# A change to a kernel

A Trainium2 kernel in raw Bass. Each change is traced through the code before it is run; then its result is given, and at the end why.

## The inputs

From the reference program:

~~~python
kernel_name = 'mk_xattn_seq_d1_seqx_r4_ef9d15'
~~~

The reference program's inputs, by name, type and shape:

~~~text
x: float32 [4, 512, 512]
ctx_2048: float32 [4, 64, 512]
L0_xattn_ln1_scale: float32 [512]
L0_xattn_ln1_offset: float32 [512]
L0_xattn_wq1: float32 [512, 2048]
L0_xattn_bq1: float32 [2048]
L0_xattn_wk1: float32 [512, 2048]
L0_xattn_bk1: float32 [2048]
L0_xattn_wv1: float32 [512, 2048]
L0_xattn_bv1: float32 [2048]
L0_xattn_wo1: float32 [2048, 512]
L0_xattn_bo1: float32 [512]
L0_xattn_bias_k1: float32 [1, 1, 16, 128]
L0_xattn_bias_v1: float32 [1, 1, 16, 128]
L0_xattn_ln2_scale: float32 [512]
L0_xattn_ln2_offset: float32 [512]
L0_xattn_wq2: float32 [512, 2048]
L0_xattn_bq2: float32 [2048]
L0_xattn_wk2: float32 [512, 2048]
L0_xattn_bk2: float32 [2048]
L0_xattn_wv2: float32 [512, 2048]
L0_xattn_bv2: float32 [2048]
L0_xattn_wo2: float32 [2048, 512]
L0_xattn_bo2: float32 [512]
L0_xattn_bias_k2: float32 [1, 1, 16, 128]
L0_xattn_bias_v2: float32 [1, 1, 16, 128]
L0_xattn_ln_mlp_scale: float32 [512]
L0_xattn_ln_mlp_offset: float32 [512]
L0_xattn_w_fc1: float32 [512, 2048]
L0_xattn_b_fc1: float32 [2048]
L0_xattn_w_fc2: float32 [2048, 512]
L0_xattn_b_fc2: float32 [512]
~~~

## The kernel

This version passes the check below. Parts that the changes do not touch are left out, as marked.

~~~python
import concourse.bass as bass
from concourse import mybir
from contextlib import ExitStack
F32 = mybir.dt.float32
F16 = mybir.dt.float16
U32 = mybir.dt.uint32
ALU = mybir.AluOpType
ACT = mybir.ActivationFunctionType
AX = mybir.AxisListType
RMAX = bass.bass_isa.ReduceOp.max
P = 128
B, Q, S, D, H, K, F = 4, 512, 64, 512, 16, 128, 2048
LAYERS = 2
C = D // P
TPB = Q // P
T = B * TPB
HS = H * S
BS = B * S
J = H // 2
G = 2
GH = H // G
FC = F // P
BLK = 512
EPS = 1e-5
QK_SCALE = float(K) ** -0.5
TOP = 2.0 ** 14
XTOP = 2.0 ** 11
LN_MAX = 23.0
EXP_MASK = 0x7F800000
WPARTS = 4
WB = FC // WPARTS
MLP_AHEAD = 3
W1_AT, W1_OUT = 8, 6
W2_AT, W2_OUT = 2, 0
VW_BANKS = 6
V_BQ, V_BK, V_BV, V_BIASK, V_BIASV, V_LNS = 0, H, 2 * H, 3 * H, 4 * H, 5 * H
# ... lines 37 to 43 left out
def program(nc, x_d, ctx_d, w_d, vec_d, rows_d, w12_d, y_d):
    with ExitStack() as ctx:
        def sb(name, shape, dt=F32):
            return ctx.enter_context(nc.sbuf_tensor(name, shape, dt))
        def sem(name):
            return ctx.enter_context(nc.semaphore(name))
# ... lines 50 to 57 left out
        hT = sb("hT", [P, 2, 2 * C, P], F16)
        xh = sb("xh", [P, D])
        xs = sb("xs", [P, 2, D], F16)
        crow = sb("crow", [P, D])
        vec = sb("vec", [P, V_ALL])
        kvb = sb("kvb", [P, LAYERS, 2, H])
        bq = sb("bq", [P, H])
        ones = sb("ones", [P, 1])
        neg_half = sb("neg_half", [P, 1])
        stats = sb("stats", [P, 6])
# ... lines 68 to 73 stand in the diff
        tot = sb("tot", [P, 2, H])
        mx = sb("mx", [P, 2, H])
        mw = sb("mw", [P, FC])
        lm = sb("lm", [P, 24])
        gm = sb("gm", [P, 24])
        msc = sb("msc", [P, G, C])
        up = sb("up", [P, 8])
# ... lines 81 to 85 left out
        UP_M, UP_VW, UP_H, UP_W1, UP_W2, UP_G = 0, 2, 3, 4, 5, 6
# ... lines 87 to 90 left out
        mblk = mreg[:].rearrange("p h (u n) -> p (h u) n", u=2)
        mblk16 = mreg[:].rearrange("p h n -> p (h n)").bitcast(F16).rearrange("p (k a n) -> p k a n", a=2, n=BLK)
        v16 = vreg[:].rearrange("p b j n -> p (b j n)").bitcast(F16).rearrange(
            "p (b j a n) -> p b j a n", b=B, j=J, a=2)
        vblk = vreg[:].rearrange("p b j n -> p (b j) n")
        vblk16 = vreg[:].rearrange("p b j n -> p (b j n)").bitcast(F16).rearrange("p (k a n) -> p k a n", a=2, n=BLK)
        cT = ls[:, 0].rearrange("p (c s) -> p c s", c=C)
        look = ls[:, 1].rearrange("p (s n) -> p s n", s=2)
        ctemp = ph[:].rearrange("p a n -> p (a n)").bitcast(F32).rearrange("p (s n) -> p s n", s=2)
        orow = qk_bias[:, 0, GH * S:]
        qk_flat = qk_bias[:].rearrange("p b n -> p (b n)")
# ... lines 102 to 107 stand in the diff
            return mreg[:, h, 0:BLK]
        def wqv_at(h):
# ... lines 110 to 114 left out
        def mlp_rows_at(b):
            flat = vblk16[:, 0:4] if b == 0 else mblk16[:, W2_AT + FC + 4 * (b - 1):W2_AT + FC + 4 * b]
            return flat.rearrange("p k a n -> p (k a n)").rearrange("p (q e t) -> p q e t", q=TPB, e=2 * C)
        pairs = [ctx.enter_context(nc.psum_tensor(f"pair{s}", [P, 2 * BLK], F32)) for s in range(2)]
        kvp = [ctx.enter_context(nc.psum_tensor(f"kvp{s}", [P, BLK], F32)) for s in range(2)]
        acc = [ctx.enter_context(nc.psum_tensor(f"acc{s}", [P, BLK], F32)) for s in range(2)]
# ... lines 121 to 124 left out
        s_row = sem("s_row")
        s_mrow = sem("s_mrow")
        s_x = [sem(f"s_x{b}") for b in range(B)]
        s_wk = [sem(f"s_wk{j}") for j in range(J)]
        s_wq = [sem(f"s_wq{j}") for j in range(J)]
        s_wv = [sem(f"s_wv{j}") for j in range(J)]
        s_wo = [sem(f"s_wo{j}") for j in range(J)]
        s_w1 = [sem(f"s_w1_{k}") for k in range(WPARTS)]
        s_w2 = [sem(f"s_w2_{k}") for k in range(WPARTS)]
        s_look = [sem(f"s_look{k}") for k in range(2)]
        s_hT = [sem(f"s_hT{k}") for k in range(2)]
        s_hm = [sem(f"s_hm{b}") for b in range(B)]
# ... lines 137 to 148 left out
        s_lookmag = sem("s_lookmag")
# ... lines 150 to 154 left out
        s_mhi = sem("s_mhi")
        s_mlo = sem("s_mlo")
# ... lines 157 to 159 left out
        s_crow = sem("s_crow")
# ... lines 161 to 164 left out
        s_bn = sem("s_bn")
        s_mv = sem("s_mv")
# ... lines 167 to 174 stand in the diff
        s_ls = sem("s_ls")
        s_top = sem("s_top")
# ... lines 177 to 185 left out
        s_plo = sem("s_plo")
        s_pv = sem("s_pv")
        s_xc = sem("s_xc")
        s_xr = sem("s_xr")
        s_mlpsc = sem("s_mlpsc")
        s_whi = sem("s_whi")
        s_wlo = sem("s_wlo")
# ... lines 193 to 197 left out
        s_fc2 = sem("s_fc2")
        s_y = sem("s_y")
# ... lines 200 to 217 stand in the diff
        def _(sp):
            x_v = x_d.rearrange("(i p) d -> p i d", p=P)
# ... lines 220 to 222 left out
            def load_wk(l, j):
                sp.dma_start(mreg[:, 2 * j:2 * j + 2, 0:BLK], w_src(l, WK, j)).then_inc(s_wk[j], 16)
# ... lines 225 to 231 stand in the diff
            def load_x(b):
# ... lines 233 to 248 stand in the diff
                    sp.wait_ge(s_pv, n - 1)
                sp.dma_start_transpose(pt_hi[:, n % 2], ph[:, 0]).then_inc(s_pthi[n % 2], 16)
            def turn_lo(n):
                sp.wait_ge(s_plo, n + 1)
                if n >= 1:
                    sp.wait_ge(s_pv, n)
                sp.dma_start_transpose(pt_lo[:], ph[:, 1]).then_inc(s_ptlo, 16)
# ... lines 256 to 264 left out
            load_wq(0, J - 1)
            sp.wait_ge(s_acc0, 1)
            sp.dma_start(crow[0:1, :], rows_d[R_BO:R_BO + 1, :]).then_inc(s_row, 16)
            load_x(0)
            for j in range(J):
# ... lines 270 to 287 stand in the diff
                        turn_rows(base + i + 2)
                    if last:
                        if i == 6:
# ... lines 291 to 311 stand in the diff
                            sp.wait_ge(s_ls, 2 * (base + 2 * TPB))
                            load_orow(l + 1)
                        if i >= 8:
                            load_wk(l + 1, i - 8)
                        if i >= 9:
                            sp.wait_ge(s_pv, base + 2 * TPB)
                            load_wq(l + 1, i - 9)
                if not last:
                    load_wq(l + 1, J - 1)
                    turn_hi(base + T - 1)
                    turn_lo(base + T - 1)
                    sp.wait_ge(s_acc0, l + 2)
                    sp.dma_start(crow[0:1, :], rows_d[R_BO + l + 1:R_BO + l + 2, :]).then_inc(s_row, 16)
                    sp.wait_ge(s_pv, base + T)
                    for j in range(J):
                        load_wo(l + 1, j)
# ... lines 328 to 342 stand in the diff
                    sp.dma_start(y_v[:, i, :], x[:, i, :]).then_inc(s_out, 16)
            sp.wait_ge(s_out, 16 * T)
        @block.gpsimd
        def _(pool):
            g = nc.gpsimd
            g.memset(neg_half[:], -0.5)
            g.memset(ones[:], 1.0).then_inc(s_const, 1)
            def all_max(count, at, cols):
                pool.wait_ge(s_lm, count)
                g.partition_all_reduce(gm[:, at:at + cols], lm[:, at:at + cols], P, RMAX).then_inc(s_gm, 1)
            def rstd_of(n):
                pool.wait_ge(s_mv, n + 1)
                g.tensor_scalar(ve[:], mv[:, 1:2], EPS, XTOP ** -2, ALU.add, ALU.mult).then_inc(s_ve, 1)
                pool.wait_ge(s_ve, n + 1)
                pool.wait_ge(s_const, 1)
                g.tensor_tensor(rstd[:], ve[:], neg_half[:], ALU.pow).then_inc(s_rstd, 1)
# ... lines 359 to 377 stand in the diff
                g.tensor_tensor(v, v, tot[:, n % 2, :].unsqueeze(2).to_broadcast([P, H, S]), ALU.mult).then_inc(s_prob, 1)
            def crow_part(l, h):
                pool.wait_ge(s_wo[h // 2], 16 * (l + 1))
                o = l * V_LAYER + V_BIASV + h
                g.tensor_scalar(ctemp[:, h % 2], wo_at(h), vec[:, o:o + 1], 1.0, ALU.mult, ALU.mult).then_inc(s_ctemp, 1)
                pool.wait_ge(s_ctemp, H * l + h + 1)
                if h:
                    pool.wait_ge(s_csum, H * l + h)
# ... lines 386 to 397 stand in the diff
                    pool.wait_ge(s_xc, base)
                g.memset(crow[:], 0.0).then_inc(s_acc0, 1)
# ... lines 400 to 402 left out
                all_max(3 + 3 * l, gm_layer(l) + 2, 2)
                if l:
# ... lines 405 to 419 stand in the diff
                normalise(base)
                rows_lo(base + 3)
                rstd_of(base + 4)
                normalise(base + 1)
# ... lines 424 to 477 stand in the diff
            def kv_evict(l, phase, j):
                u = pair_no(l, phase, j)
                act.wait_ge(s_kvmm, u + 1)
                for hh in range(2):
                    h = 2 * j + hh
                    dst = v_at(h) if phase else k_at(h)
                    last = a.activation(dst, kvp[j % 2][:, hh * BS:(hh + 1) * BS], ACT.Identity,
                                        bias=kvb[:, l, phase, h:h + 1])
                last.then_inc(s_kv, 1)
            def m_head(l, h):
# ... lines 488 to 491 left out
                a.activation(qk_bias[:, :, h * S:(h + 1) * S], acc[h % 2][:, 0:BS].rearrange("p (b s) -> p b s", b=B),
                             ACT.Copy, scale=QK_SCALE).then_inc(s_qkb, 1)
                act.wait_ge(s_mmm, n + 1)
                act.wait_ge(s_msc, G * l + h // GH + 1)
                for c in range(C):
# ... lines 497 to 518 stand in the diff
                    act.wait_ge(s_vwmm, k + 1 if b == 0 else B * (J * l + j + 1))
                    a.activation(v16[:, b, j, 0], vw_bank[(B * j + b) % VW_BANKS], ACT.Copy,
                                 scale=up[:, UP_VW:UP_VW + 1]).then_inc(s_vhi, 1)
# ... lines 522 to 527 left out
            def probs_hi(n):
                act.wait_ge(s_prob, n + 1)
                if n:
                    act.wait_ge(s_pthi[(n - 1) % 2], 16 * ((n - 1) // 2 + 1))
                a.activation(ph[:, 0], ls[:, n % 2], ACT.Copy, scale=TOP).then_inc(s_phi, 1)
            for l in range(LAYERS):
                base = T * l
                if l == 0:
                    act.wait_ge(s_kvb, 1)
                for j in range(J):
# ... lines 538 to 570 stand in the diff
                for i in range(2, T):
                    probs_hi(base + i - 1)
                    exps(base + i)
# ... lines 574 to 598 stand in the diff
            chained = [0]
            mags = [0]
            def link(instruction):
                chained[0] += 1
                instruction.then_inc(s_dve, 1)
                dve.wait_ge(s_dve, chained[0])
# ... lines 605 to 631 left out
            def m_scale(l, grp):
                at = gm_layer(l) + 2 * grp
                dve.wait_ge(s_gm, 2 + 3 * l + grp)
                link(v.tensor_scalar(bound[:, 0:1], gm[:, at:at + 1], gm[:, at + 1:at + 2], bound[:, 1 + l:2 + l],
                                     ALU.mult, ALU.mult))
                power(bound[:, 0:1], UP_M + grp)
                o = l * V_LAYER + V_LNS
                v.tensor_scalar(msc[:, grp], vec[:, o:o + C], up[:, UP_M + grp:UP_M + grp + 1], None,
                                ALU.mult).then_inc(s_msc, 1)
                dve.wait_ge(s_msc, G * l + grp + 1)
                link(v.tensor_scalar(dn_l[:, grp:grp + 1], dn[:, UP_M + grp:UP_M + grp + 1], QK_SCALE / XTOP, None,
# ... lines 643 to 655 stand in the diff
                                apply_absolute_value=True).then_inc(s_lookmag, 1)
            def row_stats(n):
                if n < T:
                    dve.wait_ge(s_x[n // TPB], 16)
                else:
                    dve.wait_ge(s_xr, n - T + 1)
                v.bn_stats(stats[:], x[:, n % T, :]).then_inc(s_bn, 1)
                dve.wait_ge(s_bn, n + 1)
                v.bn_aggr(mv[:], stats[:]).then_inc(s_mv, 1)
            def norm_rows(n):
                dve.wait_ge(s_rstd, n + 1)
                if n:
# ... lines 668 to 673 stand in the diff
                    dve.wait_ge(s_vhi, k + 1)
                    v.scalar_tensor_tensor(v16[:, b, j, 1], vw_bank[(B * j + b) % VW_BANKS], up[:, UP_VW:UP_VW + 1],
                                           v16[:, b, j, 0], ALU.mult, ALU.subtract).then_inc(s_vlo, 1)
            def tile_top(n):
                slot = n % 2
                b = n % T // TPB
                for grp in range(G):
                    at = slice(grp * BLK, (grp + 1) * BLK)
# ... lines 682 to 704 left out
            def probs_lo(n):
                dve.wait_ge(s_phi, n + 1)
                if n:
                    dve.wait_ge(s_ptlo, 16 * n)
                v.scalar_tensor_tensor(ph[:, 1], ls[:, n % 2], TOP, ph[:, 0], ALU.mult,
                                       ALU.subtract).then_inc(s_plo, 1)
            def tile_out(n):
                dve.wait_ge(s_pv, n + 1)
                dve.wait_ge(s_xc, n + 1)
                v.scalar_tensor_tensor(x[:, n % T, :], acc[n % 2][:], dn_vw[:, 0:1], x[:, n % T, :],
                                       ALU.mult, ALU.add).then_inc(s_xr, 1)
            def w_lo(k):
                landed, src, dst, col = w_block(k)
                dve.wait_ge(s_whi, k + 1)
                v.scalar_tensor_tensor(dst[:, 1], src, up[:, col:col + 1], dst[:, 0], ALU.mult,
                                       ALU.subtract).then_inc(s_wlo, 1)
# ... lines 721 to 734 left out
            for l in range(LAYERS):
                base = T * l
                last_layer = l == LAYERS - 1
                for j in range(J):
                    if l and j == 1:
                        probs_lo(base - 1)
                        tile_out(base - 2)
# ... lines 742 to 745 left out
                    if l and j == 3:
# ... lines 747 to 774 stand in the diff
                dve.wait_ge(s_lookmag, FC * (l + 1))
                at = gm_layer(l) + 4
                v.tensor_reduce(lm[:, at:at + 1], mx[:, 0, 0:J], AX.X, ALU.max)
                v.tensor_reduce(lm[:, at + 1:at + 2], mx[:, 1], AX.X, ALU.max)
# ... lines 779 to 794 stand in the diff
                row_stats(base + 4)
                vw_lo(l, 3)
                tile_sums(base + 1)
# ... lines 798 to 803 stand in the diff
                        norm_rows(base + i + 2)
# ... lines 805 to 828 stand in the diff
                        power(gm[:, gm_layer(l) + 6:gm_layer(l) + 7], col)
                        if last_layer:
                            link(v.tensor_tensor(dn_f[:, 1:2], dn[:, UP_W2:UP_W2 + 1], dn[:, UP_G:UP_G + 1], ALU.mult))
                        else:
                            at = gm_layer(l) + 6
                            link(v.tensor_scalar(bound[:, 4:5], gm[:, at:at + 1], bound[:, 3:4], float(D),
                                                 ALU.mult, ALU.mult))
# ... lines 836 to 868 stand in the diff
        def _(pe):
# ... lines 870 to 882 left out
            def m_head(l, h):
# ... lines 884 to 888 left out
                elif l:
# ... lines 890 to 901 stand in the diff
            def vw_pair(l, j):
                pe.wait_ge(s_wo[j], 16 * (l + 1))
                pe.wait_ge(s_kv, pair_no(l, 1, j) + 1)
                for b in range(B):
                    k = B * j + b
                    if k >= VW_BANKS:
                        pe.wait_ge(s_vlo, B * J * l + k - VW_BANKS + 1)
# ... lines 909 to 914 left out
                    for par in range(2):
                        last = t_.matmul(vw_bank[k % VW_BANKS][par * S:(par + 1) * S, :],
                                         v_at(2 * j + par)[:, b * S:(b + 1) * S], wo_at(2 * j + par),
                                         start=True, stop=True)
                    last.then_inc(s_vwmm, 1)
            def logits(n):
                l, i = divmod(n, T)
                b = i // TPB
# ... lines 923 to 929 stand in the diff
                    pe.wait_ge(s_ls, 2 * (n - 1))
                for grp in range(G):
                    for c in range(C):
                        for half, mhalf in ((0, 0), (0, 1), (1, 0)):
                            last = t_.matmul(pairs[slot][:, grp * BLK:(grp + 1) * BLK], hT[:, slot, half * C + c, :],
# ... lines 935 to 937 left out
            def attend(n):
# ... lines 939 to 947 left out
                for half, vhalves in ((0, (0, 1)), (1, (0,))):
                    if half:
                        pe.wait_ge(s_ptlo, 16 * (n + 1))
                    for j in range(J):
                        for vhalf in vhalves:
                            last = t_.matmul(acc[slot][:], pt_lo[:, j, :] if half else pt_hi[:, slot, j, :],
                                             v16[:, b, j, vhalf], start=(j == 0 and half + vhalf == 0),
                                             stop=(j == J - 1 and half == 1))
                last.then_inc(s_pv, 1)
            def fc1(b, f):
# ... lines 958 to 964 stand in the diff
                for c in range(C):
                    for whalf, half in ((0, 0), (0, 1), (1, 0)):
                        last = t_.matmul(kvp[f % 2][:], w[:, whalf, c * P:(c + 1) * P], rows[:, :, half * C + c, :],
                                         start=(c == 0 and whalf + half == 0), stop=(c == C - 1 and whalf == 1))
                last.then_inc(s_fc1, 1)
# ... lines 970 to 978 stand in the diff
                        pe.wait_ge(s_y, TPB * (b - 1) + q + 1)
                    for half, whalf in ((0, 0), (0, 1), (1, 0)):
                        last = t_.matmul(pairs[q // 2][:, (q % 2) * BLK:(q % 2 + 1) * BLK],
                                         gh[:, f % 2, half, q * P:(q + 1) * P], w[:, whalf],
                                         start=(f == 0 and half + whalf == 0), stop=(f == FC - 1 and half == 1))
                    if f == FC - 1 and q < TPB - 1:
                        last.then_inc(s_fc2t, 1)
                last.then_inc(s_fc2, 1)
            pe.wait_ge(s_const, 1)
            for l in range(LAYERS):
# ... lines 989 to 1003 left out
                pe.wait_ge(s_vlo, B * J * l + 27)
                t_.matmul(acc[0][:], ones[:, 0:1].to_broadcast([P, P]), crow[:], start=True, stop=True).then_inc(s_crowmm, 1)
                for i in range(2, T):
                    logits(base + i)
                    attend(base + i - 2)
# ... lines 1009 to 1025 stand in the diff
    from concourse.bass_utils import run_bass_kernel_spmd
    w = {k.replace("L0_xattn_", ""): np.asarray(v) for k, v in inputs.items()}
# ... lines 1028 to 1056 left out
~~~

## The check

Each version is built for the chip and then run in the instruction-level simulator with its race detector on. The run must end, and the outputs must be finite and agree with the reference within bounds. A version can fail by a data race, a semaphore race, a deadlock, NaN or inf, wrong values, a read of memory that it has not written, or a refusal by the build. The simulator fills memory that was never written with NaN and refuses most reads of bytes that still belong to an earlier tile. The race detector takes semaphore waits and drains, with what follows from them, as order. Queue order serves between TensorE's matmuls and transposes, except in the row-tile case below; on another engine it does not order a compute instruction's write after an earlier compute instruction's read, whatever the distance. It also counts as data races, when nothing orders them, two engines on one PSUM bank and 32-partition quadrant, reads included; two matmuls from different row tiles of one tiling mode into one bank and quadrant; and two Pool instructions in which different Q7 cores both read or both write the same 16 partitions, the cores being counted from each operand's start partition. A wait on an engine's compute instruction covers its earlier compute instructions. Most reads of SBUF or PSUM bytes last written under another tensor's name are refused, padding included.

## Change 1, to the kernel above

~~~diff
--- before.py
+++ after.py
@@ -68,6 +68,10 @@
         mv = sb("mv", [P, 2])
         ve = sb("ve", [P, 1])
         rstd = sb("rstd", [P, 1])
+        stats_m = sb("stats_m", [P, 6])
+        mv_m = sb("mv_m", [P, 2])
+        ve_m = sb("ve_m", [P, 1])
+        rstd_m = sb("rstd_m", [P, 1])
         top = sb("top", [P, 2, H])
         ntop = sb("ntop", [P, 2, H])
         etop = sb("etop", [P, 2, H])
@@ -102,6 +106,10 @@
         g32 = qk_flat[:, 0:2 * Q].rearrange("p (s n) -> p s n", s=2)
         gh = qk_flat[:, 2 * Q:4 * Q].bitcast(F16).rearrange("p (s a n) -> p s a n", s=2, a=2)
         srow_m, orow_m = vblk[:, 4], vblk[:, 5]
+        def xh_m(m):
+            return vblk[:, 6] if m < TPB else xh[:]
+        def xs_m(m):
+            return vblk16[:, 7] if m < TPB else xs[:]
         def k_at(h):
             return mreg[:, h, BLK:BLK + BS]
         def wk_at(h):
@@ -167,8 +175,16 @@
         s_ve = sem("s_ve")
         s_rstd = sem("s_rstd")
         s_xh = sem("s_xh")
-        s_xm = sem("s_xm")
-        s_xa = sem("s_xa")
+        s_mbn = sem("s_mbn")
+        s_mmv = sem("s_mmv")
+        s_mve = sem("s_mve")
+        s_mrstd = sem("s_mrstd")
+        s_mxh = sem("s_mxh")
+        s_mxm = sem("s_mxm")
+        s_mxa = sem("s_mxa")
+        s_mxhi = sem("s_mxhi")
+        s_mxlo = sem("s_mxlo")
+        s_mxc = sem("s_mxc")
         s_xhi = sem("s_xhi")
         s_xlo = sem("s_xlo")
         s_L = sem("s_L")
@@ -200,18 +216,21 @@
         block = ctx.enter_context(nc.Block())
         def pair_no(l, phase, j):
             return 2 * J * l + J * phase + j
-        MLP0 = T * LAYERS
+        ATT = T * LAYERS
         def turned(eng, n):
-            if n < MLP0:
-                eng.wait_ge(s_hT[n % 2], 16 * (n // 2 + 1))
-            else:
-                b, q = divmod(n - MLP0, TPB)
-                eng.wait_ge(s_hm[b], 16 * (q + 1))
+            eng.wait_ge(s_hT[n % 2], 16 * (n // 2 + 1))
+        def turned_m(eng, m):
+            eng.wait_ge(s_hm[m // TPB], 16 * (m % TPB + 1))
+        def w1_no(f):
+            return f if f < MLP_AHEAD else 2 * f - MLP_AHEAD + 1
+        def w2_no(f):
+            return MLP_AHEAD + 2 * f if f <= FC - MLP_AHEAD else FC + f
+        w_order = sorted([(w1_no(f), 0, f) for f in range(FC)] + [(w2_no(f), 1, f) for f in range(FC)])
         def w_block(k):
-            f = k // 2
-            if k % 2 == 0:
-                return s_w1[f // WB], vblk[:, W1_AT + f], vblk16[:, W1_OUT + f], UP_W1
-            return s_w2[f // WB], mblk[:, W2_AT + f], mblk16[:, W2_OUT + f], UP_W2
+            _, second, f = w_order[k]
+            if second:
+                return s_w2[f // WB], mblk[:, W2_AT + f], mblk16[:, W2_OUT + f], UP_W2
+            return s_w1[f // WB], vblk[:, W1_AT + f], vblk16[:, W1_OUT + f], UP_W1
         def late_blocks(f):
             return range(2 * (f + MLP_AHEAD), min(2 * (f + MLP_AHEAD + 1), 2 * FC))
         @block.sync
@@ -225,7 +244,7 @@
             def load_wq(l, j):
                 sp.dma_start(vreg[:, 0:2, j, :], w_src(l, WQ, j)).then_inc(s_wq[j], 16)
             def load_wv(l, j):
-                sp.wait_ge(s_mlo, H * l + 2 * j + 2)
+                sp.wait_ge(s_mlo, 2 * (H * l + 2 * j + 2))
                 sp.dma_start(vreg[:, 0:2, j, :], w_src(l, WV, j)).then_inc(s_wv[j], 16)
             def load_wo(l, j):
                 sp.dma_start(vreg[:, 2:4, j, :], w_src(l, WO, j)).then_inc(s_wo[j], 16)
@@ -233,16 +252,20 @@
                 sp.dma_start(x[:, b * TPB:(b + 1) * TPB, :], x_v[:, b * TPB:(b + 1) * TPB, :]).then_inc(s_x[b], 16)
             def load_orow(l):
                 sp.dma_start(orow, rows_d[R_LNO + l:R_LNO + l + 1, :].to_broadcast([P, D])).then_inc(s_orow, 16)
+            def load_look(l, n):
+                if FC * l + n >= 2:
+                    sp.wait_ge(s_lookmag, FC * l + n - 1)
+                at = (l * FC + n) * BLK
+                sp.dma_start(look[:, n % 2], w12_d[:, at:at + BLK]).then_inc(s_look[n % 2], 16)
             def turn_rows(n):
                 sp.wait_ge(s_xlo, n + 1)
-                src = xs[:].rearrange("p a d -> p (a d)")
-                if n < MLP0:
-                    if n >= 2:
-                        sp.wait_ge(s_L, 2 * (n - 1))
-                    sp.dma_start_transpose(hT[:, n % 2], src).then_inc(s_hT[n % 2], 16)
-                else:
-                    b, q = divmod(n - MLP0, TPB)
-                    sp.dma_start_transpose(mlp_rows_at(b)[:, q], src).then_inc(s_hm[b], 16)
+                if n >= 2:
+                    sp.wait_ge(s_L, 2 * (n - 1))
+                sp.dma_start_transpose(hT[:, n % 2], xs[:].rearrange("p a d -> p (a d)")).then_inc(s_hT[n % 2], 16)
+            def turn_mlp(m):
+                sp.wait_ge(s_mxlo, m + 1)
+                b, q = divmod(m, TPB)
+                sp.dma_start_transpose(mlp_rows_at(b)[:, q], xs_m(m).rearrange("p a d -> p (a d)")).then_inc(s_hm[b], 16)
             def turn_hi(n):
                 sp.wait_ge(s_phi, n + 1)
                 if n >= 2:
@@ -270,18 +293,26 @@
                 load_wo(0, j)
             for l in range(LAYERS):
                 base = T * l
+                load_look(l, 0)
+                load_look(l, 1)
                 for j in range(J):
                     load_wv(l, j)
-                if l == 0:
-                    for b in range(1, B):
-                        load_x(b)
+                    load_look(l, j + 2)
+                for n in range(J + 2, FC):
+                    load_look(l, n)
                 turn_rows(base)
                 turn_rows(base + 1)
+                if l == 0:
+                    load_x(1)
                 turn_rows(base + 2)
+                if l == 0:
+                    load_x(2)
                 last = l == LAYERS - 1
                 for i in range(1, T):
                     turn_hi(base + i - 1)
                     turn_lo(base + i - 1)
+                    if l == 0 and i == 1:
+                        load_x(3)
                     if not last and i == T - 1:
                         sp.dma_start(cT, ctx_d.rearrange("p (c s) -> p c s", c=C)).then_inc(s_ctx, 16)
                     if i + 2 < T:
@@ -291,21 +322,17 @@
                             sp.wait_ge(s_pv, base + TPB)
                             sp.dma_start(srow_m, rows_d[R_MLP_S:R_MLP_S + 1, :].to_broadcast([P, D])).then_inc(s_mrow, 16)
                             sp.dma_start(orow_m, rows_d[R_MLP_O:R_MLP_O + 1, :].to_broadcast([P, D])).then_inc(s_mrow, 16)
+                        if i >= 8 and i % 2 == 0:
+                            turn_mlp((i - 8) // 2)
                         for n in range(WPARTS):
-                            if i == 10 + n:
+                            if i == 10 + n + n // 2:
                                 sp.wait_ge(s_pv, base + 2 * TPB + TPB * (n // 2))
                                 at = W1_AT + n * WB
                                 sp.dma_start(vblk[:, at:at + WB, :].rearrange("p k n -> p (k n)"),
                                              w12_d[:, n * WB * BLK:(n + 1) * WB * BLK]).then_inc(s_w1[n], 16)
-                        if i == 13:
-                            turn_rows(MLP0)
-                        if i == 14:
-                            turn_rows(MLP0 + 1)
-                            turn_rows(MLP0 + 2)
-                            sp.wait_ge(s_xc, MLP0)
+                        if i == 15:
+                            sp.wait_ge(s_xc, ATT)
                             sp.dma_start(crow[:], rows_d[R_BFC2:R_BFC2 + 1, :].to_broadcast([P, D])).then_inc(s_row, 16)
-                        if i == 15:
-                            turn_rows(MLP0 + 3)
                     else:
                         if i == 8:
                             sp.wait_ge(s_L, 2 * (base + 2 * TPB))
@@ -328,15 +355,16 @@
                 else:
                     sp.wait_ge(s_L, 2 * (base + T))
                     for n in range(WPARTS):
+                        if n == 1:
+                            turn_hi(base + T - 1)
+                            turn_lo(base + T - 1)
                         at = W2_AT + n * WB
                         src = w12_d[:, FC * BLK + n * WB * BLK:FC * BLK + (n + 1) * WB * BLK]
                         sp.dma_start(mblk[:, at:at + WB, :].rearrange("p k n -> p (k n)"), src).then_inc(s_w2[n], 16)
-                    turn_hi(base + T - 1)
-                    turn_lo(base + T - 1)
             for b in range(B):
                 if b + 1 < B:
                     for q in range(TPB):
-                        turn_rows(MLP0 + TPB * (b + 1) + q)
+                        turn_mlp(TPB * (b + 1) + q)
                 for q in range(TPB):
                     i = TPB * b + q
                     sp.wait_ge(s_y, i + 1)
@@ -359,19 +387,28 @@
             def rows_lo(n):
                 pool.wait_ge(s_xhi, n + 1)
                 g.tensor_tensor(xs[:, 1], xh[:], xs[:, 0], ALU.subtract).then_inc(s_xlo, 1)
-            def mlp_affine(n):
-                pool.wait_ge(s_xh, n + 1)
+            def rstd_mlp(m):
+                pool.wait_ge(s_mmv, m + 1)
+                g.tensor_scalar(ve_m[:], mv_m[:, 1:2], EPS, XTOP ** -2, ALU.add, ALU.mult).then_inc(s_mve, 1)
+                pool.wait_ge(s_mve, m + 1)
+                g.tensor_tensor(rstd_m[:], ve_m[:], neg_half[:], ALU.pow).then_inc(s_mrstd, 1)
+            def affine_mlp(m):
+                pool.wait_ge(s_mxh, m + 1)
                 pool.wait_ge(s_mlpsc, 1)
-                g.tensor_tensor(xh[:], xh[:], srow_m, ALU.mult).then_inc(s_xm, 1)
-                pool.wait_ge(s_xm, n - MLP0 + 1)
-                g.tensor_tensor(xh[:], xh[:], orow_m, ALU.add).then_inc(s_xa, 1)
+                g.tensor_tensor(xh_m(m), xh_m(m), srow_m, ALU.mult).then_inc(s_mxm, 1)
+                pool.wait_ge(s_mxm, m + 1)
+                g.tensor_tensor(xh_m(m), xh_m(m), orow_m, ALU.add).then_inc(s_mxa, 1)
+            def lo_mlp(m):
+                pool.wait_ge(s_mxhi, m + 1)
+                g.tensor_tensor(xs_m(m)[:, 1], xh_m(m), xs_m(m)[:, 0], ALU.subtract).then_inc(s_mxlo, 1)
             def add_crow(n):
                 pool.wait_ge(s_xh, n + 1)
-                if n < MLP0:
-                    pool.wait_ge(s_crow, n // T + 1)
-                else:
-                    pool.wait_ge(s_row, 16 * (LAYERS + 1))
+                pool.wait_ge(s_crow, n // T + 1)
                 g.tensor_tensor(x[:, n % T, :], x[:, n % T, :], crow[:], ALU.add).then_inc(s_xc, 1)
+            def add_crow_mlp(m):
+                pool.wait_ge(s_mxh, m + 1)
+                pool.wait_ge(s_row, 16 * (LAYERS + 1))
+                g.tensor_tensor(x[:, m, :], x[:, m, :], crow[:], ALU.add).then_inc(s_mxc, 1)
             def normalise(n):
                 pool.wait_ge(s_rc, n + 1)
                 v = ls[:, n % 2].rearrange("p (h s) -> p h s", h=H)
@@ -386,12 +423,6 @@
                 else:
                     pool.wait_ge(s_row, 16 * (l + 1))
                 g.tensor_tensor(crow[:], crow[:], ctemp[:, h % 2], ALU.add).then_inc(s_csum, 1)
-            def w_hi(k):
-                landed, src, dst, col = w_block(k)
-                pool.wait_ge(landed, 16)
-                if k >= 4:
-                    pool.wait_ge(s_wlo, k - 3)
-                g.tensor_scalar(dst[:, 0], src, up[:, col:col + 1], 1.0, ALU.mult, ALU.mult).then_inc(s_whi, 1)
             for l in range(LAYERS):
                 base = T * l
                 if l:
@@ -405,15 +436,13 @@
                     pool.wait_ge(s_ptlo, 16 * base)
                 else:
                     pool.wait_ge(s_vec, 16)
-                for h in range(GH):
+                for h in range(H):
                     crow_part(l, h)
                 rstd_of(base)
                 rows_lo(base)
                 rstd_of(base + 1)
                 rows_lo(base + 1)
                 rstd_of(base + 2)
-                for h in range(GH, H):
-                    crow_part(l, h)
                 all_max(4 + 3 * l, gm_layer(l) + 4, 3)
                 rows_lo(base + 2)
                 rstd_of(base + 3)
@@ -424,54 +453,43 @@
                 for i in range(4):
                     add_crow(base + i)
                 for i in range(2, T):
+                    late = l == LAYERS - 1 and i >= 6
+                    q = (i - 6) // 2
                     if i + 2 < T:
                         add_crow(base + i + 2)
                     if i + 3 < T:
                         rstd_of(base + i + 3)
                     if i + 2 < T:
                         rows_lo(base + i + 2)
-                    if l == LAYERS - 1:
-                        if i == 13:
-                            rstd_of(MLP0)
-                            mlp_affine(MLP0)
-                            rows_lo(MLP0)
-                            rstd_of(MLP0 + 1)
-                        if i == 14:
-                            mlp_affine(MLP0 + 1)
-                            rows_lo(MLP0 + 1)
-                            rstd_of(MLP0 + 2)
-                            mlp_affine(MLP0 + 2)
-                            rows_lo(MLP0 + 2)
-                            rstd_of(MLP0 + 3)
-                        if i == 15:
-                            mlp_affine(MLP0 + 3)
-                            w_hi(0)
-                            rows_lo(MLP0 + 3)
+                    if late and i % 2 == 0 and q > 0:
+                        lo_mlp(q - 1)
                     normalise(base + i)
-            for k in range(1, 2 * MLP_AHEAD):
-                w_hi(k)
-            for q in range(TPB):
-                add_crow(MLP0 + q)
+                    if late and q < TPB:
+                        if i % 2 == 0:
+                            rstd_mlp(q)
+                        else:
+                            affine_mlp(q)
             for b in range(B):
                 for f in range(FC):
                     n = FC * b + f
-                    row = MLP0 + TPB * (b + 1) + f // 4
-                    if b + 1 < B and f % 4 == 0:
-                        rstd_of(row)
+                    m = TPB * (b + 1) + f // 3
+                    more = b + 1 < B and f < 12
+                    if more and f % 3 == 0:
+                        rstd_mlp(m)
+                    if more and f % 3 == 2:
+                        lo_mlp(m)
                     pool.wait_ge(s_gelu, n + 1)
                     if n >= 2:
                         pool.wait_ge(s_fc2, n - 1)
                     g.tensor_scalar(gh[:, f % 2, 0], g32[:, f % 2], up[:, UP_G:UP_G + 1], 1.0,
                                     ALU.mult, ALU.mult).then_inc(s_ghi, 1)
-                    if b == 0:
-                        for k in late_blocks(f):
-                            w_hi(k)
-                    if b + 1 < B and f % 4 == 1:
-                        mlp_affine(row)
-                    if b + 1 < B and f % 4 == 2:
-                        rows_lo(row)
-                    if b + 1 < B and f % 4 == 3:
-                        add_crow(row)
+                    if more and f % 3 == 1:
+                        affine_mlp(m)
+                    if f >= 12:
+                        if b == 0:
+                            add_crow_mlp(f - 12)
+                        if b + 1 < B:
+                            add_crow_mlp(TPB * (b + 1) + f - 12)
         @block.scalar
         def _(act):
             a = nc.scalar
@@ -497,22 +515,30 @@
                     last = a.activation(m16[:, h, :, c, 0, :],
                                         pairs[h % 2][:, c * BS:(c + 1) * BS].rearrange("p (b s) -> p b s", b=B),
                                         ACT.Copy, scale=msc[:, h // GH, c:c + 1])
-                last.then_inc(s_mhi, 1)
-            def look_at(l, n):
-                if l:
-                    act.wait_ge(s_plo, T * l)
-                if FC * l + n >= 2:
-                    act.wait_ge(s_lookmag, FC * l + n - 1)
-                at = (l * FC + n) * BLK
-                act.dma_start(look[:, n % 2], w12_d[:, at:at + BLK]).then_inc(s_look[n % 2], 16)
+                    if c % 2:
+                        last.then_inc(s_mhi, 1)
             def rows_hi(n):
-                if n < MLP0:
-                    act.wait_ge(s_xh, n + 1)
-                else:
-                    act.wait_ge(s_xa, n - MLP0 + 1)
+                act.wait_ge(s_xh, n + 1)
                 if n:
                     turned(act, n - 1)
                 a.activation(xs[:, 0], xh[:], ACT.Copy).then_inc(s_xhi, 1)
+            def hi_mlp(m):
+                act.wait_ge(s_mxa, m + 1)
+                if m == TPB:
+                    turned(act, ATT - 1)
+                if m:
+                    turned_m(act, m - 1)
+                a.activation(xs_m(m)[:, 0], xh_m(m), ACT.Copy).then_inc(s_mxhi, 1)
+            def w_hi(k):
+                landed, src, dst, col = w_block(k)
+                act.wait_ge(landed, 16)
+                if k == 0:
+                    act.wait_ge(s_mxlo, TPB)
+                    turned_m(act, TPB - 1)
+                _, second, f = w_order[k]
+                if f >= 2:
+                    act.wait_ge(s_wlo, (w2_no if second else w1_no)(f - 2) + 1)
+                a.activation(dst[:, 0], src, ACT.Copy, scale=up[:, col:col + 1]).then_inc(s_whi, 1)
             def vw_hi(l, j):
                 for b in range(B):
                     k = B * (J * l + j) + b
@@ -538,33 +564,24 @@
                     kv_evict(l, 0, j)
                 for h in range(H):
                     m_head(l, h)
-                    if h == 1:
-                        look_at(l, 0)
-                        look_at(l, 1)
-                    if h == 5:
-                        look_at(l, 2)
-                    if h == 9:
-                        look_at(l, 3)
                 for j in range(J):
                     kv_evict(l, 1, j)
-                    if j < 6:
-                        look_at(l, 4 + 2 * j)
-                        look_at(l, 5 + 2 * j)
-                    if j == 2:
+                    if j == 3:
                         rows_hi(base)
-                    if j == 4:
+                    if j == 5:
                         rows_hi(base + 1)
+                rows_hi(base + 2)
                 exps(base)
-                rows_hi(base + 2)
                 act.wait_ge(s_vwsc, l + 1)
                 act.wait_ge(s_csum, H * (l + 1))
                 vw_hi(l, 0)
                 vw_hi(l, 1)
+                probs_hi(base)
+                vw_hi(l, 2)
                 exps(base + 1)
-                vw_hi(l, 2)
-                probs_hi(base)
+                vw_hi(l, 3)
                 rows_hi(base + 3)
-                for j in range(3, J):
+                for j in range(4, J):
                     vw_hi(l, j)
                 act.wait_ge(s_crowmm, l + 1)
                 a.activation(crow[:], acc[0][:], ACT.Copy).then_inc(s_crow, 1)
@@ -574,25 +591,28 @@
                     if i + 2 < T:
                         rows_hi(base + i + 2)
                     if l == LAYERS - 1:
-                        if i == 13:
-                            rows_hi(MLP0)
-                        if i == 14:
-                            rows_hi(MLP0 + 1)
-                            rows_hi(MLP0 + 2)
+                        if i >= 8 and i % 2 == 0:
+                            hi_mlp((i - 8) // 2)
                         if i == 15:
-                            rows_hi(MLP0 + 3)
+                            for k in range(MLP_AHEAD):
+                                w_hi(k)
                 probs_hi(base + T - 1)
+            for k in range(MLP_AHEAD, 2 * MLP_AHEAD):
+                w_hi(k)
             for b in range(B):
                 for f in range(FC):
                     n = FC * b + f
-                    if b + 1 < B and f % 4 == 2:
-                        rows_hi(MLP0 + TPB * (b + 1) + f // 4)
+                    if b + 1 < B and f < 12 and f % 3 == 2:
+                        hi_mlp(TPB * (b + 1) + f // 3)
                     act.wait_ge(s_fc1, n + 1)
                     if n >= 2:
                         act.wait_ge(s_g, n - 1)
                     o = V_BFC1 + f
                     a.activation(g32[:, f % 2], kvp[f % 2][:], ACT.Gelu, scale=dn_f[:, 0:1],
                                  bias=vec[:, o:o + 1]).then_inc(s_gelu, 1)
+                    if b == 0:
+                        for k in late_blocks(f):
+                            w_hi(k)
         @block.vector
         def _(dve):
             v = nc.vector
@@ -643,13 +663,14 @@
                                      ALU.mult))
             def m_lo(l, h):
                 n = H * l + h
-                dve.wait_ge(s_mhi, n + 1)
                 for c in range(C):
+                    dve.wait_ge(s_mhi, 2 * n + c // 2 + 1)
                     last = v.scalar_tensor_tensor(m16[:, h, :, c, 1, :],
                                                   pairs[h % 2][:, c * BS:(c + 1) * BS].rearrange("p (b s) -> p b s", b=B),
                                                   msc[:, h // GH, c:c + 1], m16[:, h, :, c, 0, :],
                                                   ALU.mult, ALU.subtract)
-                last.then_inc(s_mlo, 1)
+                    if c % 2:
+                        last.then_inc(s_mlo, 1)
             def look_mag(l, n):
                 dve.wait_ge(s_look[n % 2], 16 * (FC // 2 * l + n // 2 + 1))
                 v.tensor_reduce(mw[:, n:n + 1], look[:, n % 2], AX.X, ALU.max,
@@ -668,6 +689,19 @@
                     dve.wait_ge(s_xlo, n)
                 v.tensor_scalar(xh[:], x[:, n % T, :], mv[:, 0:1], rstd[:, 0:1], ALU.subtract,
                                 ALU.mult).then_inc(s_xh, 1)
+            def stats_mlp(m):
+                dve.wait_ge(s_xr, T * (LAYERS - 1) + m + 1)
+                v.bn_stats(stats_m[:], x[:, m, :]).then_inc(s_mbn, 1)
+                dve.wait_ge(s_mbn, m + 1)
+                v.bn_aggr(mv_m[:], stats_m[:]).then_inc(s_mmv, 1)
+            def norm_mlp(m):
+                dve.wait_ge(s_mrstd, m + 1)
+                if m == TPB:
+                    dve.wait_ge(s_xlo, ATT)
+                if m:
+                    dve.wait_ge(s_mxlo, m)
+                v.tensor_scalar(xh_m(m), x[:, m, :], mv_m[:, 0:1], rstd_m[:, 0:1], ALU.subtract,
+                                ALU.mult).then_inc(s_mxh, 1)
             def vw_lo(l, j):
                 for b in range(B):
                     k = B * (J * l + j) + b
@@ -747,28 +781,29 @@
                         tile_out(base - 1)
                     if j == J // 2 - 1:
                         m_max(l, 0)
-                    if j == J // 2:
+                    if j == J - 2:
                         m_scale(l, 0)
                 m_max(l, 1)
-                m_scale(l, 1)
                 for h in range(H):
+                    if h == GH - 2:
+                        m_scale(l, 1)
                     m_lo(l, h)
-                    if h % 4 == 3:
-                        look_mag(l, h // 4)
+                    if h % 2:
+                        look_mag(l, h // 2)
                 for j in range(J):
-                    if j == 0:
+                    if j == 1:
                         row_stats(base)
-                    if j == 2:
+                    if j == 3:
                         norm_rows(base)
                         row_stats(base + 1)
-                    if j == 4:
+                    if j == 5:
                         norm_rows(base + 1)
                         row_stats(base + 2)
                     dve.wait_ge(s_wo[j], 16 * (l + 1))
                     magnitude(mx[:, 1, 2 * j:2 * j + 2], vreg[:, 2:4, j, :])
-                    if j < 6:
-                        look_mag(l, 4 + 2 * j)
-                        look_mag(l, 5 + 2 * j)
+                    if j < J // 2:
+                        look_mag(l, J + 2 * j)
+                        look_mag(l, J + 2 * j + 1)
                     dve.wait_ge(s_kv, pair_no(l, 1, j) + 1)
                     magnitude(mx[:, 0, j:j + 1], vreg[:, 1, j, :])
                 dve.wait_ge(s_mag, mags[0])
@@ -779,16 +814,16 @@
                 v.tensor_reduce(lm[:, at + 2:at + 3], mw[:], AX.X, ALU.max).then_inc(s_lm, 1)
                 norm_rows(base + 2)
                 row_stats(base + 3)
+                tile_top(base)
                 dve.wait_ge(s_gm, 4 + 3 * l)
                 link(v.tensor_scalar(bound[:, 0:1], gm[:, at:at + 1], gm[:, at + 1:at + 2], float(K), ALU.mult, ALU.mult))
                 power(bound[:, 0:1], UP_VW)
                 v.tensor_scalar(dn_vw[:], dn[:, UP_VW:UP_VW + 1], 1.0 / TOP, None, ALU.mult).then_inc(s_vwsc, 1)
                 dve.wait_ge(s_vwsc, l + 1)
-                tile_top(base)
                 vw_lo(l, 0)
                 tile_sums(base)
+                vw_lo(l, 1)
                 tile_top(base + 1)
-                vw_lo(l, 1)
                 vw_lo(l, 2)
                 probs_lo(base)
                 norm_rows(base + 3)
@@ -798,6 +833,8 @@
                 for j in range(4, J):
                     vw_lo(l, j)
                 for i in range(2, T):
+                    late = last_layer and i >= 6
+                    q = (i - 6) // 2
                     tile_top(base + i)
                     probs_lo(base + i - 1)
                     if i + 2 < T:
@@ -805,24 +842,16 @@
                     if i + 3 < T:
                         row_stats(base + i + 3)
                     tile_out(base + i - 2)
-                    if last_layer:
-                        if i == 12:
-                            dve.wait_ge(s_mrow, 32)
-                            link(v.tensor_scalar(srow_m, srow_m, up[:, UP_H:UP_H + 1], 1.0 / XTOP, ALU.mult, ALU.mult))
-                            v.tensor_scalar(orow_m, orow_m, up[:, UP_H:UP_H + 1], None,
-                                            ALU.mult).then_inc(s_mlpsc, 1)
-                        if i == 13:
-                            row_stats(MLP0)
-                            norm_rows(MLP0)
-                            row_stats(MLP0 + 1)
-                        if i == 14:
-                            norm_rows(MLP0 + 1)
-                            row_stats(MLP0 + 2)
-                            norm_rows(MLP0 + 2)
-                            row_stats(MLP0 + 3)
-                        if i == 15:
-                            norm_rows(MLP0 + 3)
-                            w_lo(0)
+                    if last_layer and i == 7:
+                        dve.wait_ge(s_mrow, 32)
+                        link(v.tensor_scalar(srow_m, srow_m, up[:, UP_H:UP_H + 1], 1.0 / XTOP, ALU.mult, ALU.mult))
+                        v.tensor_scalar(orow_m, orow_m, up[:, UP_H:UP_H + 1], None,
+                                        ALU.mult).then_inc(s_mlpsc, 1)
+                    if late and q < TPB:
+                        if i % 2 == 0:
+                            stats_mlp(q)
+                        else:
+                            norm_mlp(q)
                     tile_sums(base + i)
                     if i == 3:
                         col = UP_W2 if last_layer else UP_W1
@@ -836,33 +865,36 @@
                             link(v.tensor_tensor(bound[:, 4:5], bound[:, 4:5], gm[:, 4:5], ALU.add))
                             power(bound[:, 4:5], UP_G)
                             link(v.tensor_tensor(dn_f[:, 0:1], dn[:, UP_W1:UP_W1 + 1], dn[:, UP_H:UP_H + 1], ALU.mult))
-            probs_lo(MLP0 - 1)
+            w_lo(0)
             w_lo(1)
-            tile_out(MLP0 - 2)
-            for k in range(2, 2 * MLP_AHEAD):
+            w_lo(2)
+            probs_lo(ATT - 1)
+            tile_out(ATT - 2)
+            for k in range(MLP_AHEAD, 2 * MLP_AHEAD):
                 w_lo(k)
-            tile_out(MLP0 - 1)
+            tile_out(ATT - 1)
             for b in range(B):
                 for f in range(FC):
                     n = FC * b + f
-                    row = MLP0 + TPB * (b + 1) + f // 4
-                    if b + 1 < B and f % 4 == 0:
-                        row_stats(row)
+                    m = TPB * (b + 1) + f // 3
+                    more = b + 1 < B and f < 12
+                    if more and f % 3 == 0:
+                        stats_mlp(m)
                     dve.wait_ge(s_ghi, n + 1)
                     v.scalar_tensor_tensor(gh[:, f % 2, 1], g32[:, f % 2], up[:, UP_G:UP_G + 1], gh[:, f % 2, 0],
                                            ALU.mult, ALU.subtract).then_inc(s_g, 1)
                     if b == 0:
                         for k in late_blocks(f):
                             w_lo(k)
-                    if b + 1 < B and f % 4 == 0:
-                        norm_rows(row)
+                    if more and f % 3 == 0:
+                        norm_mlp(m)
                 for q in range(TPB):
                     i = TPB * b + q
                     if q < TPB - 1:
                         dve.wait_ge(s_fc2t, (TPB - 1) * b + q + 1)
                     else:
                         dve.wait_ge(s_fc2, FC * (b + 1))
-                    dve.wait_ge(s_xc, MLP0 + i + 1)
+                    dve.wait_ge(s_mxc, i + 1)
                     v.scalar_tensor_tensor(x[:, i, :], pairs[q // 2][:, (q % 2) * BLK:(q % 2 + 1) * BLK], dn_f[:, 1:2],
                                            x[:, i, :], ALU.mult, ALU.add).then_inc(s_y, 1)
         @block.tensor
@@ -890,12 +922,12 @@
                     pe.wait_ge(s_xr, T * l)
                 t_.matmul(acc[h % 2][:, 0:BS], bq[:, h:h + 1].to_broadcast([P, P]), k_at(h),
                           start=True, stop=True).then_inc(s_qkbmm, 1)
-                if h >= 2:
-                    pe.wait_ge(s_mlo, n - 1)
-                elif l:
+                pe.wait_ge(s_wq[h // 2], 16 * (l + 1))
+                if h < 2 and l:
                     pe.wait_ge(s_ls, 2 * T * l)
-                pe.wait_ge(s_wq[h // 2], 16 * (l + 1))
                 for c in range(C):
+                    if h >= 2:
+                        pe.wait_ge(s_mlo, 2 * (n - 2) + c // 2 + 1)
                     last = t_.matmul(pairs[h % 2][:, c * BS:(c + 1) * BS], wqv_at(h)[:, c * P:(c + 1) * P], k_at(h),
                                      start=True, stop=True)
                 last.then_inc(s_mmm, 1)
@@ -923,7 +955,7 @@
                 slot = n % 2
                 pe.wait_ge(s_hT[slot], 16 * (n // 2 + 1))
                 if i == 0:
-                    pe.wait_ge(s_mlo, H * (l + 1))
+                    pe.wait_ge(s_mlo, 2 * H * (l + 1))
                 elif i == 2:
                     pe.wait_ge(s_vlo, B * J * l + 30)
                 if i >= 2:
@@ -958,7 +990,7 @@
                 n = FC * b + f
                 if n >= 2:
                     pe.wait_ge(s_gelu, n - 1)
-                pe.wait_ge(s_wlo, 2 * f + 1)
+                pe.wait_ge(s_wlo, w1_no(f) + 1)
                 pe.wait_ge(s_hm[b], 16 * TPB)
                 rows = mlp_rows_at(b)
                 w = vblk16[:, W1_OUT + f]
@@ -970,9 +1002,9 @@
             def fc2(b, f):
                 n = FC * b + f
                 pe.wait_ge(s_g, n + 1)
-                pe.wait_ge(s_wlo, 2 * f + 2)
+                pe.wait_ge(s_wlo, w2_no(f) + 1)
                 if n == 0:
-                    pe.wait_ge(s_ls, 2 * MLP0)
+                    pe.wait_ge(s_ls, 2 * ATT)
                 w = mblk16[:, W2_OUT + f]
                 for q in range(TPB):
                     if f == 0 and b:
@@ -1009,17 +1041,12 @@
                 attend(base + T - 2)
             fc1(0, 0)
             fc1(0, 1)
-            attend(MLP0 - 1)
+            attend(ATT - 1)
             fc2(0, 0)
-            for b in range(B):
-                if b:
-                    fc1(b, 0)
-                    fc1(b, 1)
-                    fc2(b, 0)
-                for f in range(1, FC):
-                    if f + 1 < FC:
-                        fc1(b, f + 1)
-                    fc2(b, f)
+            for n in range(1, B * FC):
+                if n + 1 < B * FC:
+                    fc1((n + 1) // FC, (n + 1) % FC)
+                fc2(n // FC, n % FC)
 def kernel(**inputs):
     import numpy as np
     import concourse.bacc as bacc
~~~

### Trace

**Step 1. Hunks in order.**
- Buffers: `stats_m, mv_m, ve_m, rstd_m`; aliases `xh_m` (vblk 6 or `xh`) and `xs_m` (vblk16 7 or `xs`).
- Semaphores: `s_xm, s_xa` out; the `s_m*` MLP chain in, with `s_mxc`.
- Helpers: `turned_m`, `w1_no`, `w2_no`, `w_order`, a new `w_block`.
- SP: `load_look` moves here from ACT; `s_mlo` counts double; `load_x` moves later; `turn_mlp`; W1 parts at i = 10, 11, 13, 14; `turn_hi/lo` after the first W2 part.
- Pool: MLP chain apart, `w_hi` gone, `crow_part` in one run, `add_crow_mlp` at `f >= 12`.
- ACT: `s_mhi` twice a head, `hi_mlp`, `w_hi`, new order of `exps`, `vw_hi`, `probs_hi`.
- DVE: half-head `m_lo`, `m_scale` moved, look order, `stats_mlp`, `norm_mlp`, `w_lo` order, `s_mxc` wait.
- PE: half-head waits, `w1_no/w2_no` waits, flattened MLP loop.

**Step 2. Half heads.** ACT and DVE each increment at c = 1 and 3, so head n ends at 2n+2. BS is 256, so c = 0,1 fill one bank of a pair and c = 2,3 the other. DVE waits `2 * n + c // 2 + 1`, so it reads bank 0 while ACT reads bank 1. PE rewrites bank c//2 after `2 * (n - 2) + c // 2 + 1`, the half of head n-2 that read it. Last head of layer 0: `s_mlo` is 32, which `2 * H * (l + 1)` asks. `m_scale(l, 1)` precedes `m_lo(6)`, while ACT needs it only at head 8, and PE head 8 needs only head 6's halves. No cycle.

**Step 3. Look loads.** Does load 0 of layer 1 overwrite `ls[:, 1]` while `probs_lo(15)` reads it? The old `s_plo` wait is gone, but SP has already run `turn_lo(15)`, which waits `s_plo` 16. Slot reuse: load n waits `s_lookmag` n-1, which is look n-2 finished. On the DVE side, look_mag(7) follows head 15 and was loaded at j = 5; look 15 waits for 14, met at DVE j = 2. `turn_rows(0)` follows, so ACT's `rows_hi(1)` at j = 5 is served. No deadlock.

**Step 4. VW phase.** ACT now runs `vw_hi(l, 2)` before `exps(base + 1)`. All six banks have been used once by k = 5, inside `vw_hi(1)`, which preceded `exps(base + 1)` before too; DVE frees banks with `vw_lo(0)` and `vw_lo(1)`, ahead of `tile_top(base + 1)`. `probs_hi(base)` needs `normalise(base)`, which Pool runs before `rows_lo(base + 3)`. The PE order there is left out; nothing printed contradicts it.

**Step 5. MLP rows 0 to 3.** `norm_mlp(0)` at i = 7 writes vblk 6, which holds v16 of batch 0. `tile_out(base + 5)` stands before it and waits `s_pv` base+6, so attend base+3 is over. Row 0 runs: stats i = 6, norm 7, affine 7, hi 8, lo 8, turn 8. Row 3 runs: stats 12, norm and affine 13, hi, lo and turn 14. `stats_m` reuse: the norm waits `s_mrstd`, which follows `s_mmv`. `mv_m` is rewritten only after the `s_mbn` wait, which covers the earlier norm's read. `ve_m` and `rstd_m` are rewritten after `s_mmv` m+1, itself behind the earlier norm.

**Step 6. Weight blocks.** The order is w1 0,1,2, then w2 0 at 3, w1 3 at 4, and so on to w1 15 at 28, w2 13 at 29, w2 14 and 15 at 30 and 31: all 32 places once. Output block 6+f is the source of f-2; `w_hi` waits for that `w_lo`. Outputs 6 and 7 overlie `xh_m` and `xs_m`; k = 0 waits `s_mxlo` 4 and `turned_m(3)`. At i = 15 ACT's k = 2 waits `s_wlo` 1, and DVE's `w_lo(0)` needs only ACT instructions already issued. W2 parts wait for all logits. `fc2(0, 2)` wants `s_wlo` 8, given by late blocks 6 and 7 at f = 0.

**Step 7. Rows 4 to 15.** `norm_mlp(4)` waits `s_xlo` 32 and `s_mxlo` 4; `hi_mlp(4)` waits for the last attention turn of `xs`. At b = 0, the rows 4 to 7 finish by f = 11, so the `fc1(1, 0)` that PE issues ahead of `fc2(0, 15)` finds its transposes. `fc2(1, 0)` waits `s_y`, which depends on `fc2(0, 15)`, earlier in PE order. No cycle.

**Step 8. The `s_mxc` count.** DVE waits `dve.wait_ge(s_mxc, i + 1)` before updating `x[:, i, :]`, which presumes that adds come in row order. Pool at b = 0 issues two each trip:
- f = 12: m = 0 (count 1), m = 4 (2)
- f = 13: m = 1 (3), m = 5 (4)
- f = 14: m = 2 (5), m = 6 (6)
- f = 15: m = 3 (7), m = 7 (8)

So count 2 does not include row 1, nor count 4 row 3. Could another path give the order? DVE's row 0 to 3 updates need fc2(0, 15), through `s_fc2t` or `s_fc2`; that waits `s_g` 16; DVE's 16th g waits `s_ghi` 16; and a wait on Pool's ghi(15) covers Pool's earlier instructions. These include all of trips 12, 13 and 14, so rows 0, 1 and 2 are ordered.

Row 3 is different. In trip 15 the code issues ghi(15) first and `add_crow_mlp(3)` after it. For i = 3 DVE waits `s_fc2` 16 and `s_mxc` 4. The fourth increment is m = 5, from trip 13. Neither wait reaches m = 3, the seventh. Between ghi(15) and this update DVE has only the g instruction and the updates of rows 0 to 2, whose `s_mxc` waits are 1, 2 and 3. `stats_mlp(8)` comes later. Pool's add itself waits on `s_mxh` and `s_row`, neither tied to DVE's update. Thus Pool reads and writes `x[:, 3, :]` while DVE's `scalar_tensor_tensor` reads and writes it, with nothing between them. The engines run their own streams and meet only through semaphores, as the Trainium skill's architecture page says.

**Step 9. Later groups.** For b = 1, i = 4 to 6 have their adds in trips 12 to 14 of b = 0, and i = 7 waits 8, which is complete. From b = 1 on, Pool adds one row a trip (8 at count 9, and so on), so the counts agree. Only row 3 is exposed. The final store of row 3 waits `s_y` only, so it inherits the same gap.

**Step 10. Weighing.** No build refusal, unwritten read or deadlock came out of the printed lines. The gap of step 8 is in the ordering itself and does not hang on timing: even if Pool's short add usually ends before the last matmuls do, no wait or drain connects them, and between these two engines the detector takes only waits and drains, with what follows from them, as order. The forecast is a data race on `x[:, 3, :]` between Pool's `add_crow_mlp(3)` and DVE's final update.

Verdict before the run: it fails with a data race (chance of passing: 5 in 100).

### Result

The version failed with a data race.

~~~text
RaceCondition: Single-core race (core 0)
READ(x) without proper synchronization with prior op WRITE(x) which is Pool instruction #310, but this READ is only synchronized with Pool instructions through #309.
Prior Instruction I-1304 :  PL TensorTensor wait:S[s_row]>=48 out=[dt.float32@x_set+1536:[[8192, 128], [1, 512]]] in=[dt.float32@x_set+1536:[[8192, 128], [1, 512]], dt.float32@crow_set:[[512, 128], [1, 512]]] op=AluOpType.add  update:S[s_mxc]++1
Current Instruction I-4743 : DVE TensorScalarPtr wait:S[s_mxc]>=4 out=[dt.float32@x_set+1536:[[8192, 128], [1, 512]]] in=[dt.float32@pair1_set+512:[[1024, 128], [1, 512]], dt.float32@dn_f_set+1:[[2, 128], [1, 1]], dt.float32@x_set+1536:[[8192, 128], [1, 512]]] op0=AluOpType.mult reverse0=False op1=AluOpType.add reverse1=False apply_transpose=False is_tensor_scalar_addr=False is_scalar_tensor_tensor=True is_tensor_tensor_scan=False negate_second_output=False  update:S[s_y]++1
~~~

## Trying a fix

Step 8 found it: row 3 is the message's `x_set+1536`, Pool's I-1304 is `add_crow_mlp(3)`, the seventh `s_mxc` increment, and DVE's I-4743 waits only `s_mxc` 4. At b = 0 row i needs count 2 * i + 1; later groups already wait enough.

~~~diff
--- before.py
+++ after.py
@@ -895,5 +895,5 @@
                     else:
                         dve.wait_ge(s_fc2, FC * (b + 1))
-                    dve.wait_ge(s_mxc, i + 1)
+                    dve.wait_ge(s_mxc, i + 1 if b else 2 * i + 1)
                     v.scalar_tensor_tensor(x[:, i, :], pairs[q // 2][:, (q % 2) * BLK:(q % 2 + 1) * BLK], dn_f[:, 1:2],
                                            x[:, i, :], ALU.mult, ALU.add).then_inc(s_y, 1)
~~~

The new waits are 1, 3, 5 and 7, each the add of its own row; rows 4 to 15 keep counts that include theirs. Pool reaches the seventh add after ghi(15), needing only `s_mxh` 4 and `s_row` 48, neither behind DVE's update, so no deadlock appears. Stores wait `s_y` and inherit the order. The remaining risk is a second fault that this race hid in the many other moved lines. Chance of passing: 88 in 100.

The patched version passed the check.

The run confirms that waits 1, 3, 5 and 7 satisfy the checker and that no other fault shows; the patched version was not run on a chip. Only row 3 needed a larger count: by step 8 the adds of rows 1 and 2 were already ordered through `s_ghi`, so "row i needs count 2 * i + 1" asks more than the ordering did. The patch cures the fault and gives up no needed overlap, since each count is that row's own add. Reordering Pool's adds in batch 0 was another place to mend.

## Why change 1 failed

A wait for `s_mxc` i + 1 covers the add of row i only if that add is among the first i + 1 increments. Otherwise the count must be larger, or another wait must give the order. Before the change `add_crow(MLP0 + q)` ran for all four rows ahead of the batch loop, and later rows were added in row order, one every fourth trip, so count and row agreed. The Trainium skill's architecture page calls unsynced access to the same memory a real hazard. A chip could lose either addition on the row; how often the timing allows it was not run.

The trace in hindsight. Step 8 decided it, by listing the eight adds in issue order and following the `s_ghi` chain to the exact Pool instruction where it ends. Step 4 left the PE order open because those lines are not printed. The result reports the first race only, but the patched version, which changes just this wait, passed the same check. For the checker that settles steps 2 to 7 and 9: no other fault was met there, and the exposure was confined to batch 0.

To carry over. When a change alters the order or number of a producer's increments on one counting semaphore, for example by interleaving two groups of rows, list the increments in issue order and check that each consumer's count still reaches its own row. Where it does not, follow the other waits to the exact last producer instruction they cover.
